# A change to a kernel

A Trainium2 kernel in Tile for eight cores. Each change is traced through the code before it is run; then its result is given, and at the end why.

## The inputs

The reference program's inputs, by name, type and shape, before any split over the cores:

~~~text
x: bfloat16 [8, 512, 32, 32]
L0_conv_gn_w: bfloat16 [512]
L0_conv_gn_b: bfloat16 [512]
L0_conv_qkv_w: bfloat16 [1536, 512]
L0_conv_qkv_b: bfloat16 [1536]
L0_conv_proj_w: bfloat16 [512, 512]
L0_conv_proj_b: bfloat16 [512]
L1_conv_gn_w: bfloat16 [512]
L1_conv_gn_b: bfloat16 [512]
L1_conv_wq: bfloat16 [512, 512]
L1_conv_bq: bfloat16 [512]
L1_conv_wk: bfloat16 [512, 512]
L1_conv_bk: bfloat16 [512]
L1_conv_wv: bfloat16 [512, 512]
L1_conv_bv: bfloat16 [512]
L1_conv_wp: bfloat16 [512, 512]
L1_conv_bp: bfloat16 [512]
~~~

## The kernel

This version passes the check below. Parts that the changes do not touch are left out, as marked.

~~~python
import contextlib
import ml_dtypes
import numpy as np
from concourse import mybir
import concourse.bass as bass
from concourse.replica_groups import get_cc_xor_peer_info
from concourse.kernels.custom_comms.mesh import tile_mesh_allgather_device
F32 = mybir.dt.float32
BF16 = mybir.dt.bfloat16
I32 = mybir.dt.int32
I16 = mybir.dt.int16
ALU = mybir.AluOpType
ACTF = mybir.ActivationFunctionType
AX = mybir.AxisListType
EN = mybir.EngineType
G8 = [list(range(8))]
MAGIC = 12582912.0
EPS = 1e-5
R_LO, R_HI = 1e-30, 1e20
BLK = 256
NB = 4
BLOCKS = [256] * 4
SENDS = [(b, (c, c + 1)) for b in range(3) for c in (0, 2)] + [(3, (c,)) for c in range(4)]
UNITS = [(j, n0) for j in range(4) for n0 in range(0, 1024, 256)]
STEPS = [(u, s2) for u in UNITS for s2 in range(4)]
def input_shard_spec():
    c8 = ("core_a", "core_b", "hbm")
    return {
        "x": (c8, None, None, None),
        "L1_conv_wk": (None, c8),
        "L1_conv_wp": (c8, None),
    }
class Consts:
    pass
def setup_consts(tc, pool):
    nc = tc.nc
    K = Consts()
    idn = np.eye(128, dtype=np.float32)
    grp = np.kron(np.eye(8, dtype=np.float32), np.ones((16, 16), dtype=np.float32)) / 16.0
    K.tab = pool.tile([128, 256], F32, name="ctab")
# ... lines 41 to 44 left out
    K.idb = pool.tile([128, 128], BF16, name="idb")
# ... lines 46 to 51 left out
    K.tab2 = pool.tile([128, 134], F32, name="ctab2")
# ... lines 53 to 56 left out
    K.onesb = pool.tile([128, 128], BF16, name="onesb")
    K.onesf = pool.tile([128, 128], F32, name="onesf")
    K.e0 = pool.tile([128, 128], BF16, name="e0")
    K.grph = pool.tile([128, 128], F32, name="grph")
    nc.gpsimd.tensor_scalar(K.grph[:], K.grp, 0.5, None, op0=ALU.mult)
    return K
def fill_consts(tc, K):
    nc = tc.nc
    nc.gpsimd.dma_start(out=K.tab2[:], in_=K.tab2_src[:, :])
    nc.gpsimd.memset(K.onesb[:], 1.0)
    nc.gpsimd.memset(K.onesf[:], 1.0)
    nc.gpsimd.memset(K.e0[:], 0.0)
    nc.gpsimd.memset(K.e0[0:1, :], 1.0)
def gather_stats(tc, sp, st, n, tag):
    allst = sp.tile([128, 8, 2 * n], F32, name=f"allst{tag}")
    tile_mesh_allgather_device(tc, allst[:], st[:], "R p f -> S p R f", replica_groups=G8)
    return allst
def quant_params(tc, K, sp, ps, allst, n, tag):
    nc = tc.nc
    w = 2 * n
    red = sp.tile([128, w], F32, name=f"red{tag}")
    nc.vector.tensor_reduce(red[:], allst[:].rearrange("p r f -> p f r"), axis=AX.X, op=ALU.max)
    pt = ps.tile([128, 512], F32, name="pt", tag="ps")
    nc.tensor.transpose(pt[0:w, 0:128], red[:], K.idf)
    gm = sp.tile([w, 1], F32, name=f"gm{tag}")
    nc.vector.tensor_reduce(gm[:], pt[0:w, 0:128], axis=AX.X, op=ALU.max)
    yield
    pb = ps.tile([128, 512], F32, name="pb", tag="ps")
# ... lines 85 to 89 left out
    scale = sp.tile([128, n], F32, name=f"scale{tag}")
    inv = sp.tile([128, n], F32, name=f"inv{tag}")
    hi = sp.tile([128, n], F32, name=f"hi{tag}")
# ... lines 93 to 95 left out
    zr = sp.tile([128, n], F32, name=f"zr{tag}")
    lo = sp.tile([128, n], F32, name=f"lo{tag}")
# ... lines 98 to 102 left out
def group_affine_fast(tc, K, sp, pg, stats, avg, w, b, tag):
# ... lines 104 to 114 left out
    mean = sp.tile([128, 4], F32, name=f"mean{tag}")
    m2 = sp.tile([128, 4], F32, name=f"m2{tag}")
    var = sp.tile([128, 4], F32, name=f"var{tag}")
    mw = sp.tile([128, 4], F32, name=f"mw{tag}")
    rstd = sp.tile([128, 4], F32, name=f"rstd{tag}")
    sc = sp.tile([128, 4], F32, name=f"gsc{tag}")
    bi = sp.tile([128, 4], F32, name=f"gbi{tag}")
# ... lines 122 to 131 left out
def global_minmax(tc, K, sp, ps, st, n, tag):
    nc = tc.nc
    w = 2 * n
    allst = sp.tile([128, 8, w], F32, name=f"allst{tag}")
    tile_mesh_allgather_device(tc, allst[:], st[:], "R p f -> S p R f", replica_groups=G8)
    red = sp.tile([128, w], F32, name=f"red{tag}")
    nc.vector.tensor_reduce(red[:], allst[:].rearrange("p r f -> p f r"), axis=AX.X, op=ALU.max)
    pt = ps.tile([128, 512], F32, name="pt", tag="ps")
    nc.tensor.transpose(pt[0:w, 0:128], red[:], K.idf)
    gm = sp.tile([w, 1], F32, name=f"gm{tag}")
    nc.vector.tensor_reduce(gm[:], pt[0:w, 0:128], axis=AX.X, op=ALU.max)
    dg = sp.tile([w, w], F32, name=f"dg{tag}")
    nc.vector.tensor_scalar(dg[:], K.idf[0:w, 0:w], gm[:, 0:1], 0.0, op0=ALU.mult, op1=ALU.max)
    pb = ps.tile([128, 512], F32, name="pb", tag="ps")
    nc.tensor.matmul(pb[:, 0:w], lhsT=K.onesf[0:w, :], rhs=dg[:], start=True, stop=True)
    mm = sp.tile([128, w], F32, name=f"mm{tag}")
    nc.vector.tensor_copy(mm[:], pb[:, 0:w])
    scale = sp.tile([128, n], F32, name=f"scale{tag}")
    inv = sp.tile([128, n], F32, name=f"inv{tag}")
    hi = sp.tile([128, n], F32, name=f"hi{tag}")
# ... lines 152 to 154 left out
    zr = sp.tile([128, n], F32, name=f"zr{tag}")
# ... lines 156 to 159 left out
def group_affine(tc, K, sp, ps, mv, w, b, tag):
    nc = tc.nc
    pg = ps.tile([128, 512], F32, name="pg", tag="ps")
    nc.tensor.matmul(pg[:, 0:8], lhsT=K.grp, rhs=mv[:].rearrange("p t s -> p (t s)"), start=True, stop=True)
    gs = sp.tile([128, 4, 2], F32, name=f"gs{tag}")
    nc.vector.tensor_copy(gs[:], pg[:, 0:8].rearrange("p (t s) -> p t s", s=2))
    var = sp.tile([128, 4], F32, name=f"var{tag}")
# ... lines 167 to 169 left out
    rstd = sp.tile([128, 4], F32, name=f"rstd{tag}")
    nc.scalar.activation(rstd[:], var[:], ACTF.Exp, scale=-0.5)
    sc = sp.tile([128, 4], F32, name=f"gsc{tag}")
    bi = sp.tile([128, 4], F32, name=f"gbi{tag}")
# ... lines 174 to 177 left out
def body_safe(tc, ins, outs, K):
    safe = True
    nc = tc.nc
    PX = "s" if safe else "f"
    out = outs[0]
    PSUM = bass.MemoryType.PSUM
    big = tc.tile_pool(name=PX + "persist", bufs=1)
    with big as pp, tc.tile_pool(name=PX + "psc", bufs=2, space=PSUM) as psc, tc.tile_pool(
        name=PX + "ps", bufs=4, space=PSUM
    ) as ps:
        x1 = [pp.tile([128, 1024], F32, name=f"x1_{t}") for t in range(4)]
        fold = pp.tile([128, 8, 8, 64], BF16, name="fold")
        cols = pp.tile([128, 44], F32, name="cols")
        sm = pp
        st2 = pp.tile([128, 4, 2, 2], F32, name="st2")
        rall = pp.tile([128, 64], F32, name="rall")
        with tc.tile_pool(name=PX + "p1", bufs=1) as p1:
            xt = [p1.tile([128, 1024], BF16, name=f"xt{t}") for t in range(4)]
# ... lines 196 to 198 left out
            wn = [p1.tile([128, 4, 512], BF16, name=f"wn{i}") for i in range(3)]
# ... lines 200 to 204 left out
            vec = p1.tile([40, 128], BF16, name="vec")
# ... lines 206 to 223 left out
            vbc = p1.tile([128, 512], BF16, name="vbc")
# ... lines 225 to 228 left out
            pwn = p1.tile([128, 4, 512], BF16, name="pwn")
            nc.sync.dma_start(out=pwn[:], in_=ins["L0_conv_proj_w"].rearrange("(t p) c -> p t c", p=128))
            w1q = p1.tile([128, 4, 512], BF16, name="w1q")
            nc.sync.dma_start(out=w1q[:], in_=ins["L1_conv_wq"].rearrange("(t p) c -> p t c", p=128))
            w1v = p1.tile([128, 4, 512], BF16, name="w1v")
            nc.sync.dma_start(out=w1v[:], in_=ins["L1_conv_wv"].rearrange("(t p) c -> p t c", p=128))
            w1k = p1.tile([128, 4, 64], BF16, name="w1k")
            nc.sync.dma_start(out=w1k[:], in_=ins["L1_conv_wk"].rearrange("(t p) c -> p t c", p=128))
            w1p = p1.tile([64, 512], BF16, name="w1p")
            nc.sync.dma_start(out=w1p[:], in_=ins["L1_conv_wp"][:, :])
            pv = ps.tile([128, 512], BF16, name="pv", tag="ps")
# ... lines 240 to 242 left out
            bvec = p1.tile([128, 8], BF16, name="bvec")
            nc.scalar.copy(bvec[:], pv[:, 28:36])
            mv = sm.tile([128, 4, 2], F32, name="mv")
            for t in range(4):
                bs = p1.tile([128, 2, 6], F32, name=f"bs{t}")
# ... lines 248 to 250 left out
            m2 = sm.tile([128, 4], F32, name="m2")
# ... lines 252 to 254 left out
            h = [p1.tile([128, 1024], BF16, name=f"h{t}") for t in range(4)]
# ... lines 256 to 262 left out
            wT = [p1.tile([128, 4, 512], BF16, name=f"wT{i}") for i in range(3)]
            pT = p1.tile([128, 4, 512], BF16, name="pT")
            def transpose_w(dst, src, k, eng):
                pw = ps.tile([128, 512], BF16, name="pw", tag="ps")
                for j in range(4):
                    nc.tensor.transpose(pw[:, j * 128 : (j + 1) * 128], src[:, j, k * 128 : (k + 1) * 128], K.idb[:])
                if eng == "act":
                    nc.scalar.copy(dst[:, k, :], pw[:])
                else:
                    nc.vector.tensor_copy(dst[:, k, :], pw[:])
# ... lines 273 to 275 left out
            raw = [[p1.tile([128, 1024], BF16, name=f"raw{i}_{j}") for j in range(4)] for i in range(2)]
            st = sm.tile([128, 4], F32, name="stqk")
            for i in range(2):
                mx = p1.tile([128, 1024], BF16, name=f"mx{i}")
                mn = p1.tile([128, 1024], BF16, name=f"mn{i}")
                cb = (cqb, ckb)[i]
                for j in range(4):
                    pq = psc.tile([128, 1024], F32, name="pq", tag="sc")
# ... lines 284 to 306 left out
            escale = sm.tile([128, 1], F32, name="escale")
# ... lines 308 to 312 left out
            vraw = p1.tile([128, 8, 512], BF16, name="vraw")
            vmx = p1.tile([128, 512], BF16, name="vmx")
            vmn = p1.tile([128, 512], BF16, name="vmn")
            for s in range(8):
                pvv = ps.tile([128, 512], F32, name="pvv", tag="ps")
# ... lines 318 to 326 left out
            stv = sm.tile([128, 2], F32, name="stv")
# ... lines 328 to 330 left out
            q = [p1.tile([128, 1024], BF16, name=f"q{j}") for j in range(4)]
            kp = [p1.tile([128, 1024], BF16, name=f"kp{hd}") for hd in range(8)]
# ... lines 333 to 335 left out
            with tc.tile_pool(name=PX + "y", bufs=2) as yp:
                for j in range(4):
                    for i in (1, 0):
                        y = yp.tile([128, 1024], F32, name="y", tag="y")
# ... lines 340 to 346 left out
                va = p1.tile([128, 8, 8, 65], BF16, name="va")
                nc.gpsimd.memset(va[:, :, :, 64:65], 1.0)
                for s2 in range(4):
                    y = yp.tile([128, 1024], F32, name="y", tag="y")
# ... lines 351 to 363 left out
                w1pT = p1.tile([128, 4, 64], BF16, name="w1pT")
                pp_ = ps.tile([128, 512], BF16, name="pp_", tag="ps")
# ... lines 366 to 368 left out
                fmine = p1.tile([128, 8, 64], BF16, name="fmine")
                fbm = p1.tile([1, 2, 64], BF16, name="fbm")
                pf = ps.tile([128, 512], F32, name="pf", tag="ps")
                for kind in range(2):
                    L, R = ((w1q, w1k), (w1v, w1pT))[kind]
# ... lines 374 to 383 left out
                pf2 = ps.tile([128, 512], F32, name="pf2", tag="ps")
                for kind in range(2):
                    R = (w1k, w1pT)[kind]
# ... lines 387 to 398 left out
                fbp = p1.tile([128, 2, 64], BF16, name="fbp")
                fbg = p1.tile([128, 2, 8, 64], BF16, name="fbg")
# ... lines 401 to 405 left out
                pc = ps.tile([128, 512], F32, name="pc", tag="ps")
# ... lines 407 to 415 left out
                fcol = pp.tile([128, 8], F32, name="fcol")
                nc.vector.tensor_copy(fcol[:], pc[:, 0:8])
                nc.vector.tensor_tensor(fcol[:, 4:8], fcol[:, 4:8], cbp, op=ALU.add)
            with tc.tile_pool(name=PX + "att", bufs=2) as ap:
                PT = {}
                av = {}
                def scores_fast(u, s):
                    j, n = divmod(u, 2)
                    if s == 0:
                        PT[u] = ap.tile([128, 8, 2, 512], BF16, name="PT", tag="PT")
                    pq = psc.tile([128, 2, 512], F32, name="pq", tag="sc")
# ... lines 427 to 435 left out
                def scores_safe(u, c):
                    j, n = divmod(u, 2)
                    if c == 0:
                        PT[u] = ap.tile([128, 8, 2, 512], BF16, name="PT", tag="PT")
                    h2, tt = divmod(c, 4)
                    t = n * 4 + tt
                    pq = psc.tile([128, 1024], F32, name="pq", tag="sc")
# ... lines 443 to 451 left out
                def softmax_rows_T(pq, scale_ap, imm, dst):
                    rm = ap.tile([128, 1], F32, name="rm", tag="rm")
# ... lines 454 to 458 left out
                    pr = ap.tile([128, 1024], BF16, name="pr", tag="pr")
                    nc.scalar.activation(pr[:], pq[:], ACTF.Exp, bias=rm[:, 0:1], scale=scale_ap if imm is None else imm)
                    pt = ps.tile([128, 8, 128], BF16, name="ptr", tag="ps")
# ... lines 462 to 464 left out
                def av_chunk(u, c):
# ... lines 466 to 468 left out
                    if tt == 0:
                        av[u, h2] = ps.tile([128, 4, 65], F32, name="av", tag="ps")
                    a = av[u, h2]
                    for s in range(8):
# ... lines 473 to 478 left out
                        )
                asb = {}
                def av_norm(u, h2):
                    if h2 == 0:
                        asb[u] = ap.tile([128, 4, 2, 64], BF16, name="asb", tag="asb")
                    a = av[u, h2]
                    rr = rall[:, (u * 2 + h2) * 4 : (u * 2 + h2) * 4 + 4]
                    nc.vector.reciprocal(rr, a[:, :, 64])
                    nc.vector.tensor_tensor(asb[u][:, :, h2, :], a[:, :, 0:64], rr.unsqueeze(2).broadcast_to([128, 4, 64]), op=ALU.mult)
                def proj_unit(u):
                    j, n = divmod(u, 2)
                    pt = ps.tile([128, 512], BF16, name="pta", tag="ps")
                    for tt in range(4):
                        nc.tensor.transpose(pt[:, tt * 128 : (tt + 1) * 128], asb[u][:, tt].rearrange("p h c -> p (h c)"), K.idb[:])
                    aT = ap.tile([128, 512], BF16, name="aT", tag="aT")
                    nc.vector.tensor_scalar(aT[:], pt[:], sv[:, 0:1], None, op0=ALU.mult)
                    for o in range(4):
                        pj = ps.tile([128, 512], F32, name="pj", tag="ps")
                        nc.tensor.matmul(pj[:], lhsT=pT[:, j, o * 128 : (o + 1) * 128], rhs=aT[:], start=True, stop=True)
                        xs = x1[o][:, n * 512 : (n + 1) * 512]
                        if j < 3:
                            nc.vector.tensor_tensor(xs, pj[:], xs, op=ALU.add)
                        else:
                            nc.vector.scalar_tensor_tensor(xs, pj[:], 1.0, xs, op0=ALU.mult, op1=ALU.add, accum_out=st2[:, o, n, 0:1])
                            junk = ap.tile([128, 512], BF16, name="junk", tag="junk")
# ... lines 504 to 508 left out
                for u in range(9):
                    for c in range(8):
                        if u < 8:
                            sc_fn(u, c)
                        if u > 0:
                            av_chunk(u - 1, c)
                            if c in (3, 7):
                                av_norm(u - 1, c // 4)
                        if u > 1 and c == 1:
                            proj_unit(u - 2)
                proj_unit(7)
        mv1 = sm.tile([128, 4, 2], F32, name="mv1")
# ... lines 521 to 523 left out
        with tc.tile_pool(name=PX + "l1", bufs=1) as lp, tc.tile_pool(name=PX + "l1b", bufs=2) as lb:
            recv = [lp.tile([128, 8, 4, BLK], BF16, name=f"recv{b}") for b in range(NB)]
            h1 = [lp.tile([128, 1024], BF16, name=f"h1_{t}") for t in range(4)]
# ... lines 527 to 533 left out
            g = [lp.tile([128, 1024], BF16, name=f"g{t}") for t in range(4)]
            for i in range(4):
                pq = psc.tile([128, 1024], F32, name="pq", tag="sc")
# ... lines 537 to 549 left out
            vp = lp.tile([128, 8, 512], BF16, name="vp")
            for m in range(8):
                pvv = ps.tile([128, 512], F32, name="pvv", tag="ps")
# ... lines 553 to 567 left out
            fl = lp.tile([128, 2 * NB + 2], F32, name="fl")
            def l1_scores(b):
                P1[b] = lb.tile([128, 8, BLK], BF16, name="P1", tag="P1")
                n0 = b * BLK
                if not safe:
                    for mq in range(2):
                        pq = psc.tile([128, 4, BLK], F32, name="pq", tag="sc")
# ... lines 575 to 585 left out
                else:
                    for nt in range(BLK // 128):
                        nn = n0 + nt * 128
                        pq = psc.tile([128, 1024], F32, name="pq", tag="sc")
# ... lines 590 to 598 left out
                        rm = lb.tile([128, 1], F32, name="rm", tag="rm")
                        nc.vector.tensor_reduce(rm[:], pq[:], axis=AX.X, op=ALU.max)
                        nc.vector.tensor_scalar(rm[:], rm[:], -SC1, None, op0=ALU.mult)
                        pr = lb.tile([128, 1024], BF16, name="pr", tag="pr")
                        nc.scalar.activation(pr[:], pq[:], ACTF.Exp, bias=rm[:, 0:1], scale=SC1)
                        pt = ps.tile([128, 8, 128], BF16, name="ptr", tag="ps")
# ... lines 605 to 607 left out
                f4 = lb.tile([128, 4, BLK], BF16, name="f4", tag="f4")
# ... lines 609 to 611 left out
                rinv[b] = (lb.tile([128, BLK], F32, name="rinv", tag="rinv"), f4)
            def l1_out(b):
                n0 = b * BLK
                ri, f4 = rinv[b]
                pz = ps.tile([128, 512], F32, name="pz", tag="ps")
                nc.tensor.matmul(pz[:, 0:BLK], lhsT=K.onesb[:], rhs=f4[:, 0], start=True, stop=True)
                nc.vector.reciprocal(ri[:], pz[:, 0:BLK])
                ot = lb.tile([128, 4, BLK], BF16, name="ot", tag="ot")
                for cc2 in range(2):
                    po = ps.tile([128, 2, BLK], F32, name="po", tag="ps")
# ... lines 622 to 627 left out
                    tmp = lb.tile([128, 2, BLK], F32, name="tmp", tag="tmp")
# ... lines 629 to 644 left out
def body_fast(tc, ins, outs, K):
    nc = tc.nc
    out = outs[0]
    PSUM = bass.MemoryType.PSUM
    with tc.manual_schedule(engines={EN.PE, EN.Activation, EN.DVE}), tc.tile_pool(name="persist", bufs=1) as pp, tc.tile_pool(
        name="psc", bufs=2, space=PSUM
    ) as psc:
        x1 = [pp.tile([128, 1024], F32, name=f"x1_{t}") for t in range(4)]
        fold = pp.tile([128, 8, 8, 64], BF16, name="fold")
        colsG = pp.tile([128, 8], F32, name="colsG")
        colsA = pp.tile([128, 8], F32, name="colsA")
        colsB = pp.tile([128, 24], F32, name="colsB")
        fcol = pp.tile([128, 8], F32, name="fcol")
        st2 = pp.tile([128, 4, 4, 2], F32, name="st2")
        rall = pp.tile([128, 64], F32, name="rall")
# ... lines 660 to 663 left out
        warm = pp.tile([128, 512], BF16, name="warm")
        nc.vector.memset(warm[:], 0.0)
        def warm_pe(n):
            pw = psc.tile([128, 1024], F32, name="pwarm", tag="sc")
            for _ in range(n):
                nc.tensor.matmul(pw[:, 0:512], lhsT=warm[:, 0:128], rhs=warm[:], start=True, stop=True)
        with tc.tile_pool(name="p1", bufs=1) as p1, tc.tile_pool(name="ring", bufs=17) as rp, contextlib.ExitStack() as stack:
            raw = [[p1.tile([128, 1024], BF16, name=f"raw{i}_{j}") for j in range(4)] for i in range(2)]
            vraw = p1.tile([128, 8, 512], BF16, name="vraw")
            q = [p1.tile([128, 1024], BF16, name=f"q{j}") for j in range(4)]
            kp = [p1.tile([128, 1024], BF16, name=f"kp{hd}") for hd in range(4)]
            va = p1.tile([128, 8, 8, 65], BF16, name="va")
            pT = p1.tile([128, 4, 512], BF16, name="pT")
            fmine = p1.tile([128, 8, 64], BF16, name="fmine")
            fbp = p1.tile([128, 2, 64], BF16, name="fbp")
            fbg = p1.tile([128, 2, 8, 64], BF16, name="fbg")
            def quant1(y, src, inv, eng="dve"):
                if eng == "act":
                    nc.scalar.activation(y, src, ACTF.Copy, scale=inv)
                else:
                    nc.vector.tensor_scalar(y, src, inv, None, op0=ALU.mult)
            def quant2(dst, y, lo, hi):
                nc.vector.tensor_scalar(dst, y, hi, lo, op0=ALU.min, op1=ALU.max)
            p0 = stack.enter_context(tc.tile_pool(name="p0", bufs=1))
            ap = stack.enter_context(tc.tile_pool(name="att", bufs=2))
            with tc.tile_pool(name="ps", bufs=4, space=PSUM) as ps:
                xt = [p0.tile([128, 1024], BF16, name=f"xt{t}") for t in range(4)]
# ... lines 691 to 693 left out
                wn = [p0.tile([128, 4, 512], BF16, name=f"wn{i}") for i in range(3)]
                wv_ = ins["L0_conv_qkv_w"].rearrange("(j h t c) k -> t h c j k", h=2, t=3, c=64)
                vecG = p0.tile([8, 128], BF16, name="vecG")
                vecA = p0.tile([8, 128], BF16, name="vecA")
                vecB = p0.tile([24, 128], BF16, name="vecB")
                qb = ins["L0_conv_qkv_b"].rearrange("(j h t c) -> t j h c", h=2, t=3, c=64)
                def load_rows(dst, i, r):
                    d = dst[i * 4 : i * 4 + 4, :]
                    if len(r.shape) == 3:
                        d = d.rearrange("p (h c) -> p h c", h=2)
                    nc.gpsimd.dma_start(out=d, in_=r)
                def row4(name):
                    return ins[name].rearrange("(a b) -> a b", b=128)
# ... lines 707 to 714 left out
                vbc = p0.tile([128, 512], BF16, name="vbc")
# ... lines 716 to 723 left out
                w1q = p0.tile([128, 4, 512], BF16, name="w1q")
                nc.sync.dma_start(out=w1q[:], in_=ins["L1_conv_wq"].rearrange("(t p) c -> p t c", p=128))
                w1k = p0.tile([128, 4, 64], BF16, name="w1k")
                nc.sync.dma_start(out=w1k[:], in_=ins["L1_conv_wk"].rearrange("(t p) c -> p t c", p=128))
                w1p = p0.tile([64, 512], BF16, name="w1p")
                nc.sync.dma_start(out=w1p[:], in_=ins["L1_conv_wp"][:, :])
                w1v = p0.tile([128, 4, 512], BF16, name="w1v")
                nc.sync.dma_start(out=w1v[:], in_=ins["L1_conv_wv"].rearrange("(t p) c -> p t c", p=128))
                pwn = p0.tile([128, 4, 512], BF16, name="pwn")
# ... lines 733 to 735 left out
                wT = [p0.tile([128, 4, 512], BF16, name=f"wT{i}") for i in range(3)]
                def transpose_w_pe(src, k):
                    pw = ps.tile([128, 512], BF16, name="pw", tag="ps")
                    for j in range(4):
                        nc.tensor.transpose(pw[:, j * 128 : (j + 1) * 128], src[:, j, k * 128 : (k + 1) * 128], K.idb[:])
                    return pw
                def transpose_w(dst, src, k):
                    pw = transpose_w_pe(src, k)
                    nc.scalar.copy(dst[:, k, :], pw[:])
                def transpose_vec(vec, n):
                    pv = ps.tile([128, 512], BF16, name="pv", tag="ps")
                    nc.tensor.transpose(pv[:, 0:n], vec[:], K.idb[0:n, 0:n])
                    return pv
                mv = pp.tile([128, 4, 2], F32, name="mv")
                junk = p0.tile([128, 1024], BF16, name="junk0")
                mvh = pp.tile([128, 2], F32, name="mvh")
                for t in (0, 2, 3):
                    bs = p0.tile([128, 2, 6], F32, name=f"bs{t}")
# ... lines 754 to 766 left out
                pg = ps.tile([128, 512], F32, name="pg", tag="ps")
# ... lines 768 to 793 left out
                h = [p0.tile([128, 1024], BF16, name=f"h{t}") for t in range(4)]
# ... lines 795 to 798 left out
                stp = pp.tile([128, 4, 4], F32, name="stp")
                nc.vector.memset(stp[:, 1:4:2, 3:4], 0.0)
                def minmax_tree(mx, mn, w, cx, cn):
                    while w > 256:
                        w //= 2
                        nc.vector.tensor_tensor(mx[:, 0:w], mx[:, 0:w], mx[:, w : 2 * w], op=ALU.max)
                        nc.vector.tensor_tensor(mn[:, 0:w], mn[:, 0:w], mn[:, w : 2 * w], op=ALU.min)
                    nc.vector.tensor_reduce(cx, mx[:, 0:w], axis=AX.X, op=ALU.max)
                    nc.vector.tensor_reduce(cn, mn[:, 0:w], axis=AX.X, op=ALU.min, negate=True)
                def project_qk(i, between):
                    mx = p0.tile([128, 1024], BF16, name="mx", tag="mx")
                    mn = p0.tile([128, 1024], BF16, name="mn", tag="mn")
                    cb = (cqb, ckb)[i]
                    for j in range(4):
                        r = raw[i][j]
                        if i == 0 and j == 3:
                            for n in range(2):
                                sl = slice(n * 512, n * 512 + 512)
                                ph = ps.tile([128, 512], F32, name="ph", tag="ps")
# ... lines 818 to 827 left out
                        pq = psc.tile([128, 1024], F32, name="pq", tag="sc")
# ... lines 829 to 845 left out
                vmx = p0.tile([128, 1024], BF16, name="vmx")
                vmn = p0.tile([128, 1024], BF16, name="vmn")
                vv = vraw[:].rearrange("p (a b) c -> p a (b c)", b=2)
                def q_transposes(j):
                    for k in ((0, 1), (2,), (3,), ())[j]:
                        transpose_w(wT[0], wn[0], k)
# ... lines 852 to 854 left out
                bvec = p0.tile([128, 8], BF16, name="bvec")
# ... lines 856 to 858 left out
                def v_transposes(j):
                    transpose_w(wT[2], wn[2], j)
                    if j == 2:
                        transpose_w(wT[2], wn[2], 3)
                project_qk(0, v_transposes)
                stqk = pp.tile([128, 4], F32, name="stqk")
                nc.vector.tensor_reduce(stqk[:], stp[:], axis=AX.X, op=ALU.max)
                allqk = gather_stats(tc, pp, stqk, 2, "qk")
                w1pT = p0.tile([128, 4, 64], BF16, name="w1pT")
                def v_mm(s, ks):
                    pq, sl = vps[s]
                    for k in ks:
                        nc.tensor.matmul(pq[:, sl], lhsT=h[k][:, s * 128 : (s + 1) * 128], rhs=wT[2][:, k, :], start=k == 0, stop=False)
                def v_bias(s):
                    pq, sl = vps[s]
                    nc.tensor.matmul(pq[:, sl], lhsT=K.e0[:], rhs=vbc[:], start=False, stop=True)
                vps = {}
                def v_alloc(s2):
                    pq = psc.tile([128, 1024], F32, name="pq", tag="sc")
                    for b in range(2):
                        vps[2 * s2 + b] = (pq, slice(b * 512, b * 512 + 512))
                    return pq
# ... lines 881 to 885 left out
                pp_ = ps.tile([128, 512], BF16, name="pp_", tag="ps")
# ... lines 887 to 900 left out
                def quant_ops(j):
                    def y(i):
                        ya[i, j] = p1.tile([128, 1024], I16, name=f"y{i}", tag=f"y{i}")
                        quant1(ya[i, j][:], raw[i][j][:], iqk[:, i : i + 1])
                    def k2(c0=0, c1=1024):
                        quant2(kp[j][:, c0:c1], ya[1, j][:, c0:c1], lqk[:, 1:2], hqk[:, 1:2])
                    def q2(c0=0, c1=1024):
                        quant2(q[j][:, c0:c1], ya[0, j][:, c0:c1], lqk[:, 0:1], hqk[:, 0:1])
                    return y, k2, q2
# ... lines 910 to 915 left out
                escale = pp.tile([128, 1], F32, name="escale")
                nc.vector.scalar_tensor_tensor(escale[:], sqk[:, 0:1], 0.125, sqk[:, 1:2], op0=ALU.mult, op1=ALU.mult)
                PT = {}
                def scores(i):
                    (j, n0), s2 = STEPS[i]
                    pq = psc.tile([128, 2, 2, 256], F32, name="pq", tag="sc")
# ... lines 922 to 932 left out
                    PT[i] = rp.tile([128, 2, 2, 256], BF16, name="PT", tag="PT")
# ... lines 934 to 942 left out
                vmx2 = p0.tile([128, 512], BF16, name="vmx2")
                vmn2 = p0.tile([128, 512], BF16, name="vmn2")
# ... lines 945 to 949 left out
                for b in range(2):
                    ph = ps.tile([128, 512], F32, name="ph", tag="ps")
# ... lines 952 to 962 left out
                vmx, vmn = vmx2, vmn2
                stv = pp.tile([128, 2], F32, name="stv")
                minmax_tree(vmx, vmn, 512, stv[:, 0:1], stv[:, 1:2])
                allv = gather_stats(tc, pp, stv, 1, "v")
            with tc.tile_pool(name="pav", bufs=2, space=PSUM) as pav, tc.tile_pool(name="pm", bufs=2, space=PSUM) as pm:
                av = {}
                asb = {}
                aT = {}
                def av_step(i):
                    (j, n0), s2 = STEPS[i]
                    u = i // 4
                    if s2 == 0:
                        av[u] = pav.tile([128, 512], F32, name="av", tag="av")[:, 0:260].rearrange("p (m c) -> p m c", c=65)
                    for b in range(2):
                        for h2 in range(2):
                            for tt in range(2):
                                nc.tensor.matmul(
                                    av[u][:, tt * 2 + h2, :],
                                    lhsT=PT[i][:, h2, b, tt * 128 : (tt + 1) * 128],
                                    rhs=va[:, 2 * s2 + b, 2 * j + h2, :],
                                    start=s2 == 0 and b == 0 and tt == 0 and h2 == 0,
                                    stop=s2 == 3 and b == 1,
                                    skip_group_check=True,
                                )
                    if s2 == 3:
                        asb[u] = ap.tile([128, 4, 64], BF16, name="asb", tag="asb")
                        r0 = j * 16 + n0 // 64
                        rr = rall[:, r0 : r0 + 4]
                        a = av[u]
                        nc.vector.reciprocal(rr, a[:, :, 64])
                        nc.vector.tensor_tensor(asb[u][:], a[:, :, 0:64], rr.unsqueeze(2).broadcast_to([128, 4, 64]), op=ALU.mult)
                def proj_t(u):
                    pt = (pav.tile([128, 512], BF16, name="pta", tag="av") if u == 15 else pm.tile([128, 512], BF16, name="pta", tag="pm"))
                    for tt in range(2):
                        nc.tensor.transpose(
                            pt[:, tt * 128 : (tt + 1) * 128], asb[u][:, 2 * tt : 2 * tt + 2].rearrange("p h c -> p (h c)"), K.idb[:]
                        )
                    aT[u] = ap.tile([128, 256], BF16, name="aT", tag="aT", bufs=3)
                    if u == 15:
                        nc.scalar.activation(aT[u][:], pt[:, 0:256], ACTF.Copy, scale=sv[:, 0:1])
                    else:
                        nc.vector.tensor_scalar(aT[u][:], pt[:, 0:256], sv[:, 0:1], None, op0=ALU.mult)
                def proj_o(u, o):
                    j, n0 = UNITS[u]
                    pj = pm.tile([128, 512], F32, name="pj", tag="pm")
                    nc.tensor.matmul(pj[:, 0:256], lhsT=pT[:, j, o * 128 : (o + 1) * 128], rhs=aT[u][:], start=True, stop=True)
                    xs = x1[o][:, n0 : n0 + 256]
                    if j < 3:
                        nc.vector.tensor_tensor(xs, pj[:, 0:256], xs, op=ALU.add)
                    else:
                        nc.vector.scalar_tensor_tensor(xs, pj[:, 0:256], 1.0, xs, op0=ALU.mult, op1=ALU.add, accum_out=st2[:, u - 12, o, 0:1])
                def squares(u, o, eng):
                    j, n0 = UNITS[u]
                    jk = ap.tile([128, 256], BF16, name="junk", tag=f"junk{eng}")
                    xs = x1[o][:, n0 : n0 + 256]
                    if eng == "act":
                        nc.scalar.activation(jk[:], xs, ACTF.Square, accum_out=st2[:, u - 12, o, 1:2])
                    else:
                        nc.vector.scalar_tensor_tensor(jk[:], xs, 1.0, xs, op0=ALU.mult, op1=ALU.mult, accum_out=st2[:, u - 12, o, 1:2])
                def v_quant():
                    yv = {}
                    def first(s2):
                        yv[s2] = ap.tile([128, 1024], I16, name="yv", tag="yv")
                        quant1(yv[s2][:], vv[:, s2], iv[:, 0:1])
                    def second(s2):
                        quant2(
                            va[:, 2 * s2 : 2 * s2 + 2, :, 0:64].rearrange("p a h c -> p (a h) c"),
                            yv[s2][:].rearrange("p (g c) -> p g c", c=64),
                            lv[:, 0:1],
                            hv[:, 0:1],
                        )
                    return first, second
                pfs = {}
                def fold_part(kind, c):
                    L, R = ((w1q, w1k), (w1v, w1pT))[kind]
                    if c == 0 and kind == 0:
                        pfs[0] = pm.tile([128, 512], F32, name="pf", tag="pm")
# ... lines 1040 to 1048 left out
                def fold_bias():
                    pf2 = pm.tile([128, 512], F32, name="pf2", tag="pm")
                    for kind in range(2):
                        R = (w1k, w1pT)[kind]
# ... lines 1053 to 1061 left out
                def fold_send(pf2):
                    nc.vector.tensor_copy(fmine[:].rearrange("p a b -> p (a b)"), pfs[0][:])
                    nc.vector.tensor_copy(fbp[0:1].rearrange("p a b -> p (a b)"), pf2[0:1, 0:128])
                    tile_mesh_allgather_device(tc, fold[:], fmine[:], "R p k f -> S p k R f", replica_groups=G8)
                    tile_mesh_allgather_device(tc, fbg[:], fbp[:], "R p k f -> S p k R f", replica_groups=G8)
                def fold_cols():
                    pc = pm.tile([128, 512], F32, name="pc", tag="pm")
# ... lines 1069 to 1079 left out
                class TagPool:
                    def tile(self, *a, **k):
                        k["tag"] = "av"
                        return pav.tile(*a, **k)
                def proj_w_transpose(k):
                    pw = pm.tile([128, 512], BF16, name="pw", tag="pm")
                    for j in range(4):
                        nc.tensor.transpose(pw[:, j * 128 : (j + 1) * 128], pwn[:, j, k * 128 : (k + 1) * 128], K.idb[:])
                    return lambda: nc.vector.tensor_copy(pT[:, k, :], pw[:])
                qv = quant_params(tc, K, pp, TagPool(), allv, 1, "v")
                N = len(STEPS)
                LAG = 16
                QV0 = 5
                AV0 = 7
                nav = 0
                pend = []
                sq = []
                turn = []
                def one_av(i):
                    nonlocal nav
                    av_step(nav)
                    nav += 1
                    if nav % 4 == 0:
                        turn.append((i + (1 if nav > 4 else 3), nav // 4 - 1))
                def piece_t(i):
                    _, u = turn.pop(0)
                    proj_t(u)
                    pend.extend((i + 2, u, k) for k in range(4))
                def piece_o(i):
                    _, u, o = pend.pop(0)
                    proj_o(u, o)
                    if u >= 12:
                        sq.append((i + 2, u, o))
                def burst(i, room):
                    go = True
                    while go:
                        go = False
                        if room > 0.13 and (turn and turn[0][0] <= i or pend and pend[0][0] <= i):
                            if turn and turn[0][0] <= i:
                                piece_t(i)
                            else:
                                piece_o(i)
                            room -= 0.131
                            go = True
                        if room > 0.26 and nav < min(N, i - 1, i - AV0 if i < AV0 + 4 else N):
                            one_av(i)
                            room -= 0.267
                            go = True
                for i in range(N):
                    while nav <= i - LAG:
                        one_av(i)
                    if i > 2:
                        scores(i)
                    if i == 3:
                        for c in range(8):
                            fold_part(c // 4, c % 4)
                    if i == 4:
                        fold_send(fold_bias())
                    if i == QV0:
                        next(qv)
                    if i == QV0 + 1:
                        sv, iv = next(qv)
                        pcopies = [proj_w_transpose(0)]
                        vq1, vq2 = v_quant()
                        vq1(0)
                        lv, hv = next(qv)
                        for s2 in range(4):
                            vq2(s2)
                            if s2 < 3:
# ... lines 1149 to 1160 left out
                    if 7 <= i <= 8:
                        dummy = pav.tile([128, 512], F32, name="dummy", tag="av")
                        nc.tensor.matmul(dummy[:], lhsT=warm[:, 0:128], rhs=warm[:], start=True, stop=True)
                    if i % 2 == 1:
                        burst(i, 1.1 if i < 16 else 0.65 if i in (17, 19) else 0.95 if i < N - 12 else 0.95)
                        if i == 13:
                            pcopies[1]()
                    if sq and sq[0][0] <= i < N - 1 and sq[0][1] == 12:
                        squares(*sq.pop(0)[1:], "dve")
                        if sq and sq[0][0] <= i and sq[0][1] == 12:
                            squares(*sq.pop(0)[1:], "dve")
                for i in range(N, N + N - nav):
                    one_av(i)
                    if turn and turn[0][0] < i:
                        piece_t(N)
                    elif pend:
                        piece_o(N)
                for k in range(2):
                    if pend:
                        piece_o(N)
                early = [p[1:] for p in sq]
                for u, o in early[:8]:
                    squares(u, o, "act")
                late = early[8:]
                while turn:
                    piece_t(N)
                rest = [p[1:] for p in pend]
                pg = pav.tile([128, 512], F32, name="pg", tag="av")
                ga = group_affine_fast(
# ... lines 1190 to 1196 left out
                for u, o in late[1:] + rest:
                    squares(u, o, "dve" if u == 15 and o == 3 else "act")
                next(ga)
                next(ga)
                warm_pe(7)
                gsc1, gbi1 = next(ga)
        with tc.tile_pool(name="l1", bufs=1) as lp, tc.tile_pool(name="l1b", bufs=2) as lb, tc.tile_pool(
            name="ps1", bufs=4, space=PSUM
        ) as ps:
            NB = len(BLOCKS)
            starts = [sum(BLOCKS[:b]) for b in range(NB)]
            recv = [lp.tile([128, 8, len(cts), BLOCKS[b]], BF16, name=f"recv{i}") for i, (b, cts) in enumerate(SENDS)]
            h1 = [lp.tile([128, 1024], BF16, name=f"h1_{t}") for t in range(4)]
            for n in range(2):
                sl = slice(n * 512, n * 512 + 512)
                for t in range(4):
                    if t == 3 or (n == 1 and t == 2):
                        nc.scalar.activation(h1[t][:, sl], x1[t][:, sl], ACTF.Identity, bias=gbi1[:, t : t + 1], scale=gsc1[:, t : t + 1])
                    else:
# ... lines 1216 to 1218 left out
            g = [lp.tile([128, 1024], BF16, name=f"g{t}") for t in range(4)]
            for i0 in (0, 2):
                pgq = {i: psc.tile([128, 1024], F32, name="pq", tag="sc") for i in (i0, i0 + 1)}
# ... lines 1222 to 1236 left out
            vp = lp.tile([128, 8, 512], BF16, name="vp")
            def l1_v(m):
                pvv = ps.tile([128, 512], F32, name="pvv", tag="ps")
# ... lines 1240 to 1254 left out
            fl = lp.tile([128, 2 * NB], F32, name="fl")
            MB = max(BLOCKS)
            def l1_scores(b, sums=True):
                w = BLOCKS[b]
                n0 = starts[b]
                P1[b] = lb.tile([128, 8, MB], BF16, name="P1", tag="P1")
                per = min(1024 // w, 8)
                for mq in range(8 // per):
                    pq = psc.tile([128, 1024], F32, name="pq", tag="sc")
# ... lines 1264 to 1277 left out
                f4 = lb.tile([128, 4, MB], BF16, name="f4", tag="f4")
# ... lines 1279 to 1282 left out
            def l1_norm(b):
                w = BLOCKS[b]
                pz = ps.tile([128, 512], F32, name="pz", tag="ps")
                nc.tensor.matmul(pz[:, 0:w], lhsT=K.onesb[:], rhs=F4[b][:, 0, 0:w], start=True, stop=True)
                ri = lb.tile([128, MB], F32, name="rinv", tag="rinv")
                nc.scalar.activation(ri[:, 0:w], pz[:, 0:w], ACTF.Ln)
                nc.scalar.activation(ri[:, 0:w], ri[:, 0:w], ACTF.Exp, scale=-1.0)
                RI[b] = ri
            RI = {}
            PO = {}
            def l1_mm(b, cc2):
                w = BLOCKS[b]
                po = PO[b, cc2] = ps.tile([128, 2, 256], F32, name="po", tag="ps")
                for c, ct in enumerate(cc2):
                    for m in range(8):
                        nc.tensor.matmul(
                            po[:, c, 0:w], lhsT=vp[:, m, ct * 128 : (ct + 1) * 128], rhs=P1[b][:, m, 0:w], start=m == 0, stop=m == 7
                        )
            def l1_evac(b, cc2):
                w = BLOCKS[b]
                n0 = starts[b]
                nn = len(cc2)
                po = PO[b, cc2]
                ri = RI[b]
                ot = lb.tile([128, nn, w], BF16, name="ot", tag=f"ot{nn}", bufs=3)
                tmp = lb.tile([128, 2, MB], F32, name="tmp", tag="tmp")
                nc.vector.tensor_tensor(tmp[:, 0:nn, 0:w], po[:, 0:nn, 0:w], ri[:, 0:w].unsqueeze(1).broadcast_to([128, nn, w]), op=ALU.mult)
                for c, ct in enumerate(cc2):
                    nc.vector.tensor_tensor(ot[:, c, :], tmp[:, c, 0:w], x1[ct][:, n0 : n0 + w], op=ALU.add)
                return ot
            orr = out.rearrange("b c h w -> b c (h w)").rearrange("b (t p) n -> p b t n", p=128)
            gall = lp.tile([128, 8, 1], F32, name="gall")
            with tc.collective(replica_groups=G8, shared_outs=[r[:] for r in recv] + [gall[:]], sems=len(SENDS) + 1) as cc:
# ... lines 1316 to 1342 left out
                def out_part(i):
                    b, cts = SENDS[i]
                    l1_mm(b, cts)
                    if b not in RI:
                        l1_norm(b)
                    send(i, l1_evac(b, cts))
                def window(b):
                    w = BLOCKS[b]
                    nc.vector.tensor_reduce(fl[:, 2 * b : 2 * b + 1], RI[b][:, 0:w], axis=AX.X, op=ALU.max)
                    nc.vector.tensor_reduce(fl[:, 2 * b + 1 : 2 * b + 2], RI[b][:, 0:w], axis=AX.X, op=ALU.min)
# ... lines 1353 to 1371 left out
                mm_ = lp.tile([128, 4], F32, name="mm_")
# ... lines 1373 to 1375 left out
                good = lp.tile([128, 1], F32, name="good")
                nc.vector.scalar_tensor_tensor(good[:], mm_[:, 1:2], R_LO, mm_[:, 0:1], op0=ALU.is_ge, op1=ALU.mult)
                P = P1[3]
                w = BLOCKS[3]
                f2 = lb.tile([128, 2, MB], BF16, name="f2", tag="f4")
                nc.vector.tensor_tensor(f2[:], P[:, 0:2], P[:, 2:4], op=ALU.add)
                nc.vector.tensor_tensor(f2[:, 0], f2[:, 0], f2[:, 1], op=ALU.add)
                def last_mm(ct, ms):
                    for m in ms:
                        nc.tensor.matmul(
                            PO[3, (ct,)][:, 0, 0:w],
                            lhsT=vp[:, m, ct * 128 : (ct + 1) * 128],
                            rhs=P[:, m, 0:w],
                            start=m == 0,
                            stop=m == 7,
                        )
                for ct in range(4):
                    PO[3, (ct,)] = ps.tile([128, 2, 256], F32, name="po", tag="ps")
                    last_mm(ct, range(4))
                pz = psc.tile([128, 1024], F32, name="pz", tag="sc")
# ... lines 1396 to 1400 left out
                RI[3] = lb.tile([128, MB], F32, name="rinv", tag="rinv")
# ... lines 1402 to 1413 left out
            pfl = ps.tile([128, 512], F32, name="pfl", tag="ps")
            nc.tensor.matmul(pfl[0:1, 0:8], lhsT=K.onesf[:, 0:1], rhs=gall[:].rearrange("p r f -> p (r f)"), start=True, stop=True)
            fsum = lp.tile([1, 1], F32, name="fsum")
            nc.vector.tensor_reduce(fsum[:], pfl[0:1, 0:8], axis=AX.X, op=ALU.add)
            flag = pp.tile([1, 1], I32, name="flag")
# ... lines 1419 to 1421 left out
def kernel(tc, ins, outs):
    with tc.tile_pool(name="consts", bufs=1) as cp:
        K = setup_consts(tc, cp)
        bad = body_fast(tc, ins, outs, K)
        with tc.If(bad == 1, preferred_fallthrough_block=False):
            body_safe(tc, ins, outs, K)
~~~

## The check

Each version is built for the chip and then run in the instruction-level simulator with its race detector on. The run must end, and the outputs must be finite and agree with the reference within bounds. A version can fail by a data race, a semaphore race, a deadlock, NaN or inf, wrong values, a read of memory that it has not written, or a refusal by the build. The simulator fills memory that was never written with NaN and refuses most reads of bytes that still belong to an earlier tile. Tile gives a tile its slot at its first write; tiles of one tag take their slots in the order in which the code first writes them, while other ready work may be reordered; a deadlock over slots is found when the kernel is built. The race detector takes semaphore waits and drains, with what follows from them, as order. Queue order serves between TensorE's matmuls and transposes, except in the row-tile case below; on another engine it does not order a compute instruction's write after an earlier compute instruction's read, whatever the distance. It also counts as data races, when nothing orders them, two engines on one PSUM bank and 32-partition quadrant, reads included; two matmuls from different row tiles of one tiling mode into one bank and quadrant; and two Pool instructions in which different Q7 cores both read or both write the same 16 partitions, the cores being counted from each operand's start partition. A wait on an engine's compute instruction covers its earlier compute instructions. Most reads of SBUF or PSUM bytes last written under another tensor's name are refused, padding included.

## Change 1, to the kernel above

~~~diff
--- before.py
+++ after.py
@@ -985,7 +985,7 @@
                                     skip_group_check=True,
                                 )
                     if s2 == 3:
-                        asb[u] = ap.tile([128, 4, 64], BF16, name="asb", tag="asb")
+                        asb[u] = ap.tile([128, 4, 64], BF16, name="asb", tag="asb", bufs=3)
                         r0 = j * 16 + n0 // 64
                         rr = rall[:, r0 : r0 + 4]
                         a = av[u]
@@ -997,7 +997,7 @@
                         nc.tensor.transpose(
                             pt[:, tt * 128 : (tt + 1) * 128], asb[u][:, 2 * tt : 2 * tt + 2].rearrange("p h c -> p (h c)"), K.idb[:]
                         )
-                    aT[u] = ap.tile([128, 256], BF16, name="aT", tag="aT", bufs=3)
+                    aT[u] = ap.tile([128, 256], BF16, name="aT", tag="aT", bufs=4)
                     if u == 15:
                         nc.scalar.activation(aT[u][:], pt[:, 0:256], ACTF.Copy, scale=sv[:, 0:1])
                     else:
@@ -1112,14 +1112,18 @@
                         sq.append((i + 2, u, o))
                 def burst(i, room):
                     go = True
+                    most = 9
+                    if 19 < i and turn and turn[0][0] <= i:
+                        most, room = 2, 1.07
                     while go:
                         go = False
-                        if room > 0.13 and (turn and turn[0][0] <= i or pend and pend[0][0] <= i):
+                        if room > 0.13 and most > 0 and (turn and turn[0][0] <= i or pend and pend[0][0] <= i):
                             if turn and turn[0][0] <= i:
                                 piece_t(i)
                             else:
                                 piece_o(i)
                             room -= 0.131
+                            most -= 1
                             go = True
                         if room > 0.26 and nav < min(N, i - 1, i - AV0 if i < AV0 + 4 else N):
                             one_av(i)
~~~

### Trace

1. Hunks in order.
   - `asb` gets `bufs=3` (pool `att` default 2): one more [128, 4, 64] BF16 slot, 512 B per partition.
   - `aT` goes from `bufs=3` to `bufs=4`: 256 BF16, 512 B per partition.
   - `burst` gains `most`. When `19 < i` and a turn is ready, `most, room = 2, 1.07`; each piece costs one `most`. This moves PE, DVE and Activation work in `manual_schedule`. No semaphore, shape or PSUM tag changes.

2. Space. Growth is 1 KiB per partition of SBUF. The total cannot be formed from the printed lines, and the growth is small. PSUM pools are untouched.

3. Trips up to i=19 match the old version: `most = 9` cannot bind, since room 1.1 pays for at most 8 pieces of 0.131. By hand: i=9 gives nav 2; i=11, 6; i=13, 10; i=15, 13 with `piece_t` of units 0 and 1; i=17, 14 with unit 2 and o(0,0); i=19, 15 with o(0,1), o(0,2). `pend` then holds 9.

4. Middle trips.
   - i=21: no turn is ready, so room is 0.95: o(0,3), av, o(1,0), av, o(1,1); nav 17, turn (22,3).
   - i=23: the cap applies: t(3), av, o(1,2), av, av; nav 20, room 0.007.
   - i=25: t(4), o(1,3), nav 23.
   - i=27: three o pieces of unit 2, nav 25.
   - i=29: t(5), o(2,3), nav 28.
   - i=31: t(6), o(3,0); the bound `i - 1` = 30 stops nav at 30.
   - i=33: o(3,1..3), nav 32.
   - i=35: t(7), o(4,0), nav 34.
   
   From there the period is four: one trip with a turn, one with three o pieces; nav = i-1.

5. Can `aT` run out of slots in program order, stalling the DVE and PE queues? t(4) at i=25 takes the slot of aT[0], whose last reader o(0,3) came at i=21. t(6) at 31 needs aT[2], finished by o(2,3) at 29. t(7) at 35 needs aT[3], finished at 33. Four units are live at each peak, 16 pieces in `pend`, exactly four slots. Three slots would not serve t(4), because aT[1] still had o(1,3) to come.

6. Can `asb` block? Unit u's write occurs at its fourth av step, and t(u) follows in the next odd trip's burst. No writer reaches u+3 first, so three slots suffice.

7. Does an earlier av step read an unwritten PT? The step's index is at most i-2, and `scores(i)` precedes `burst` in the trip. PT ring: nav stays well above `i - LAG`, so 17 slots hold. `va` was quantised before i=9.

8. Last trips. i=59: t(13), o(10,0). i=61: o(10,1..3), nav 60. i=63: t(14), o(11,0), nav 62. Then `range(64, 66)`: each runs one av and one o, giving o(11,1), o(11,2), with nav 64 and turn (66,15). The two extra `piece_o` emit o(11,3) and o(12,0). `while turn` emits t(15): aT[15] takes aT[11]'s slot, whose last reader is now issued. Units 12 to 15 fill the four slots.

9. What does the tail receive? `sq` holds only (12,0), so `early` has one entry, `late` is empty, and `rest` has 15 pairs. In the old schedule nav ended at 59, `early` had ten entries, `late` two, and `rest` six. The printed `late[1:] + rest` accepts an empty list and squares every remaining pair once: 1 + 15 = 16, all of `st2`'s second column. Lines 1190 to 1196, which presumably issue `rest` and the first of `late`, are left out. Indexing an empty `late` there would stop the build; this cannot be settled from the page.

10. Does the reordering disturb x1? `pend` stays first in, first out, so the sums over j keep their order for each x1 slice, and each square follows its projection provided the hidden lines issue `rest`. Tile tracks these reads and writes and generates the waits. `pta` for u=15 uses tag `av`: the earlier holder av[14] was read by its normalisation at nav 60. The `pm` tiles are each consumed in the piece that fills them, so no cycle arises.

11. Weighing. No printed line produces a race or stale read. The riskiest new access is the write of aT[15] over aT[11], closed by o(11,3) being issued by the last two `piece_o` calls before `while turn`. The remaining exposure is the unseen use of `late`. A pass is forecast, with a build refusal as the main alternative.

Verdict before the run: it passes the check (chance of passing: 66 in 100).

### Result

The version passed the check.

## Why change 1 passed

A near version deadlocked:

~~~text
concourse.bass_interp.DeadlockException: Deadlock detected!
Tile aT_1309 (needed by I-1310, InstTensorScalarPtr from kernel.py::1004) is waiting for a slot of tag 'aT' (without tag= or offset=, a tile's tag is its name) of pool 'att' (bufs=3); all of that tag's slots are held by aT_1114, aT_1167, aT_1260.
Tile pj_1345 (needed by I-1346, InstMatmult from kernel.py::1008) is waiting for a slot of tag 'pm' of pool 'pm' (bufs=2); all of that tag's slots are held by pj_1320, pta_1306.
If the tiles on a line above must be live at the same time, raise bufs= for their tag or give some of them another tag.
[cut]
~~~

From that version to this one:

~~~diff
--- before.py
+++ after.py
@@ -986,5 +986,5 @@
                                 )
                     if s2 == 3:
-                        asb[u] = ap.tile([128, 4, 64], BF16, name="asb", tag="asb")
+                        asb[u] = ap.tile([128, 4, 64], BF16, name="asb", tag="asb", bufs=3)
                         r0 = j * 16 + n0 // 64
                         rr = rall[:, r0 : r0 + 4]
@@ -998,5 +998,5 @@
                             pt[:, tt * 128 : (tt + 1) * 128], asb[u][:, 2 * tt : 2 * tt + 2].rearrange("p h c -> p (h c)"), K.idb[:]
                         )
-                    aT[u] = ap.tile([128, 256], BF16, name="aT", tag="aT", bufs=3)
+                    aT[u] = ap.tile([128, 256], BF16, name="aT", tag="aT", bufs=4)
                     if u == 15:
                         nc.scalar.activation(aT[u][:], pt[:, 0:256], ACTF.Copy, scale=sv[:, 0:1])
~~~

It holds because `aT` has four slots. With the capped `burst`, `piece_t` for unit 6 runs at i=31, while unit 3 still has all four projections to come. Units 3, 4, 5 and 6 are then live, and 16 pieces are in `pend`. `tag="aT", bufs=4` gives unit 6 the slot of unit 2, whose last reader, o(2,3), was issued at i=29.

The near version had three slots. Its message has `aT_1309` waiting on `aT_1114`, `aT_1167` and `aT_1260`. The id spacing fits units 3 to 6, so this is likely t(6); the message names no unit.

The cycle then closes through `pm`, `bufs=2`. `pta_1306` waits for its reader I-1310, which has no slot. `pj_1320`, likely o(3,0), waits for its add, which follows I-1310 on the Vector engine. `pj_1345`, likely o(3,1), finds no `pm` slot, so unit 3 is never finished with and `aT_1114` never freed.

The deciding rule, a tile waiting until its tag has a free slot, comes from the message. The message names no `asb` tile.

On a chip. No chip run of this version is shown, and a pass in the simulator leaves that open.

The trace in hindsight. The forecast was right, and step 5's count of four live units decided it.

- Step 5, "Three slots would not serve t(4)": false, likely. Only o(1,3) was outstanding, and one `pm` slot beside `pta` could serve it; the ids point to t(6). "16 pieces" is true at t(6) and at each later turn up to t(14); after t(4) there are 13.
- Step 6, "t(u) follows in the next odd trip's burst": false for unit 0, normalised at i=11 and transposed at i=15, and for unit 15, normalised at i=65 and transposed after the loops. Three slots still suffice.
- Step 10, "consumed in the piece that fills them, so no cycle arises": the reason does not suffice, since the near version consumes them in the same way and its cycle runs through two `pm` tiles. Four `aT` slots prevent it.

The other schedule counts recount correctly, the old tail's ten, two and six included. Step 9 rested on left-out lines; the pass settles its doubt about an empty `late`.

To carry over. When a change to a hand-ordered schedule lets producers run ahead of consumers, count at each producer the units whose last reader is still to be issued. Then check whether those readers can get their own PSUM slots while the producer waits.
